# A change to a kernel

A Trainium2 kernel in raw Bass for eight cores. Each change is traced through the code before it is run; then its result is given, and at the end why.

## The inputs

The reference program's inputs, by name, type and shape, before any split over the cores:

~~~text
x: float32 [4, 512, 512]
ctx_1024: float32 [4, 512, 256]
fside_BxSx2_0: float32 [4, 512, 2]
L0_xattn_Wq: float32 [512, 512]
L0_xattn_Wkv: float32 [256, 1024]
L0_xattn_Wout: float32 [512, 512]
L0_xattn_bout: float32 [512]
L0_ffn_w1: float32 [2048, 512]
L0_ffn_w2: float32 [512, 2048]
L0_ffn_gamma: float32 [512]
~~~

## The kernel

This version passes the check below. Parts that the changes do not touch are left out, as marked.

~~~python
from contextlib import ExitStack
import math
import numpy as np
import concourse.bass as bass
from concourse import mybir
F32 = mybir.dt.float32
BF16 = mybir.dt.bfloat16
ALU = mybir.AluOpType
ACT = mybir.ActivationFunctionType
AX = mybir.AxisListType
CORES = 8
P = 128
B, N, DIM = 4, 512, 512
CTX = 256
HEADS, HD = 32, 16
HIDDEN = 2048
SHARES = CORES // B
KEYS = N
QUERIES = N // SHARES
SPAN = KEYS + QUERIES
KT, QT = KEYS // P, QUERIES // P
TILES = KT + QT
CH, CCH, HCH = DIM // P, CTX // P, HIDDEN // P
HPC = P // HD
GH = 4
GROUPS = HEADS // GH
SLOTS = GROUPS
PARTS, TERMS = 3, 6
Q_PART, K_PART = (0, 0, 0, 1, 1, 2), (0, 1, 2, 0, 1, 0)
ROWS = TERMS * HD
MROWS = 2 * GH
A_TILES = GH * QT
PAIRED = 2
OCH = (GROUPS - PAIRED) // 2
W_LOADS = (0, 2048, 4096, 5120, 6144, 8192), (0, 2048, 4096, 6144, 8192)
SUM_PIECE = 1024
SUM_PIECES = CH * HIDDEN // SUM_PIECE
SUM1_SLOTS, SUM2_SLOTS = (2, 3), (5, 6, 9, 10, 13, 14, 17, 18)
TOTAL_GROUPS = (1, 5)
CUTS = {(3, 3): (0,), (3, 5): (1,), (4, 3): (2,), (5, 3): (3,), (5, 5): (4,), (6, 7): (5, 6, 7)}
LAST_CUTS = 8, 9
VECTOR_CUTS, SIGNED = 10, 6
EARLY = 4
START_FILLERS = 11
QUARTERS = 4
QUARTER = HIDDEN // QUARTERS
QUANTIZED = ({"vector": (0,), "gpsimd": (1, 2, 3)}, {"vector": (0, 1), "gpsimd": (2, 3)})
SCALE = 1.0 / math.sqrt(HD)
FREQS = [float(np.float32(10000.0) ** np.float32(-i / 4)) for i in range(4)]
ROUND = 12582912.0
TWO_PI_HI = 6.28125
TWO_PI_LO = 2 * math.pi - TWO_PI_HI
PI_F32 = 3.1415925
LN_EPS = 1e-5
RMS_EPS = 1e-6
class Room:
    def __init__(self, free):
        self.free, self.at = free, 0
    def take(self, *shape):
        size = math.prod(shape)
        piece = self.free[:, self.at:self.at + size]
        self.at += size
        if len(shape) == 1:
            return piece
        names = "abcd"[:len(shape)]
        return piece.rearrange(f"p ({' '.join(names)}) -> p {' '.join(names)}", **dict(zip(names, shape)))
def build(nc, A):
    out_dram = nc.dram_tensor("out_dram", (OCH, 2 * GH, 2, HD, QUERIES), F32, kind="Internal").ap()
    with ExitStack() as ctx:
        sb = lambda name, shape, dt=F32: ctx.enter_context(nc.sbuf_tensor(name, shape, dt))
        ps = lambda name, banks=1: ctx.enter_context(nc.psum_tensor(name, [P, banks * 512], F32))
        sem = nc.alloc_semaphore
# ... lines 73 to 76 left out
        x_in = sb("x_in", [P, QT, DIM])
# ... lines 78 to 89 left out
        k_t = sb("k_t", [P, SLOTS, GH, KEYS], BF16)
        v = sb("v", [P, KT, HEADS, 2 * HD])
        weights = sb("weights", [P, KT, GH * QUERIES])
        selector = sb("selector", [P, GH])
# ... lines 94 to 108 left out
        w_mean = sb("w_mean", [P, 2])
        w_scale = sb("w_scale", [P, 2])
        early = Room(tern[:, :, :].rearrange("p m c -> p (m c)").bitcast(F32))
        wq = early.take(CH, DIM)
        wk = early.take(CCH, DIM)
        wv = early.take(CCH, DIM)
        ctx_t = early.take(CCH, KEYS)
        x_t = early.take(CH, QUERIES)
# ... lines 117 to 127 left out
        rot = roped.take(3, SPAN)
        rot_b = roped.take(2, SPAN)
        parts = roped.take(2 * PARTS * SPAN // 2).bitcast(BF16).rearrange("p (u r t) -> p u r t", u=2, r=PARTS)
# ... lines 131 to 153 left out
        LATE_PIECES = -(-late.at // SUM_PIECE)
        ps_a = [ps("ps_a0"), ps("ps_a1")]
        ps_b = [ps("ps_b0", 2), ps("ps_b1", 2)]
        ps_t = ps("ps_t")
        ps_o = ps("ps_o")
        pos_landed, wk_landed, ctx_landed = sem("pos_landed"), sem("wk_landed"), sem("ctx_landed")
        x_landed = [sem(f"x_landed{n}") for n in range(QT)]
        wq_landed, wv_landed, wout_landed, const_landed = sem("wq_landed"), sem("wv_landed"), sem("wout_landed"), sem("const_landed")
        w_landed = [[sem(f"w_landed{m}_{c}") for c in range(len(W_LOADS[m]) - 1)] for m in range(2)]
        pool_step, consts_made, chain = sem("pool_step"), sem("consts_made"), sem("chain")
        angles_done, sines, trig_spread, trig_turned, tables = sem("angles_done"), sem("sines"), sem("trig_spread"), sem("trig_turned"), sem("tables")
        var_done, rstd_done, xn_done, xn_turned, xt_done = sem("var_done"), sem("rstd_done"), sem("xn_done"), sem("xn_turned"), sem("xt_done")
        k_done, q_done, v_done, v_copied = sem("k_done"), sem("q_done"), sem("v_done"), sem("v_copied")
        k_roped, q_roped, added = sem("k_roped"), sem("q_roped"), sem("added")
        first_added, first_high, first_rest = sem("first_added"), sem("first_high"), sem("first_rest")
        first_mid, first_low = sem("first_mid"), sem("first_low")
        high_done, mid_done = sem("high_done"), sem("mid_done")
        rest_done, low_done = [[sem(f"{name}{c}") for c in range(CH)] for name in ("rest_done", "low_done")]
        w_summed1, w_summed2, w_total_in, w_total, w_scaled = sem("w_summed1"), sem("w_summed2"), sem("w_total_in"), sem("w_total"), sem("w_scaled")
        filler_made = sem("filler_made")
        pool_made = sem("pool_made")
        w_rounded, signs_made, cut_made = sem("w_rounded"), sem("signs_made"), sem("cut_made")
        selector_made, first_selector, selectors, v_ones = sem("selector_made"), sem("first_selector"), sem("selectors"), sem("v_ones")
        qk_landed = [sem(f"qk_landed{c}") for c in range(CH)]
        a_done, a_taken = sem("a_done"), sem("a_taken")
        neg_high, neg_ready, neg_turned, neg_copied = sem("neg_high"), sem("neg_ready"), sem("neg_turned"), sem("neg_copied")
# ... lines 180 to 195 left out
        CHUNK_MOVED = 16 * 2 * TERMS
# ... lines 197 to 200 left out
        with nc.Block() as block:
            @block.sync
            def _(sp):
                def move_keys(c, part):
                    for term in range(TERMS):
                        if K_PART[term] == part:
                            sp.dma_start(k_t[term_rows(term), 2 * c:2 * c + 2, :, :].rearrange("d g h t -> d (g h) t"),
                                         parts[:, c % 2, part, 0:KEYS]).then_inc(qk_landed[c], 16)
                def move_queries(c, part):
                    for term in range(TERMS):
                        if Q_PART[term] == part:
                            sp.dma_start(q_t[term_rows(term), 2 * c:2 * c + 2, :, :].rearrange("d g h t -> d (g h) t"),
                                         parts[:, c % 2, part, KEYS:SPAN]).then_inc(qk_landed[c], 16)
                def move_first(k, part):
                    sp.wait_ge((first_high, first_mid, first_low)[part], k + 1)
                    (move_keys, move_queries)[k](0, part)
                def move_part(c, part):
                    if part == 0:
                        sp.wait_ge(high_done, c)
                    elif part == 1:
                        sp.wait_ge(mid_done, c)
                    else:
                        sp.wait_ge(low_done[c], 1)
                    move_keys(c, part)
                    move_queries(c, part)
                def load_w(m, c):
                    first, end = W_LOADS[m][c], W_LOADS[m][c + 1]
                    at = P * (m * CH * HIDDEN + first)
                    sp.dma_start(w_raw[:, m, first:end], A["w"][at:at + P * (end - first)].rearrange("(p k) -> p k", p=P)).then_inc(w_landed[m][c], 16)
                def store_out(g):
                    sp.wait_ge(o_copied, g + 1)
                    sp.dma_start(out_dram[g // 2, GH * (g % 2):GH * (g % 2) + GH].rearrange("h e d t -> (h e d) t"), o_sb[:, g % 2, :]).then_inc(o_stored[g], 16)
                def load_out(c):
                    for g in (2 * c, 2 * c + 1):
                        sp.wait_ge(o_stored[g], 16)
                    for e, to in ((0, o_t), (1, sums_t)):
                        sp.dma_start(to[:, c, :], out_dram[c, :, e, :, :]).then_inc(o_landed[c], 16)
                sp.dma_start(pos, A["pos"]).then_inc(pos_landed, 16)
                sp.dma_start(wk, A["wk"]).then_inc(wk_landed, 16)
                sp.dma_start(ctx_t, A["ctx_t"]).then_inc(ctx_landed, 16)
                for n in range(QT):
                    sp.dma_start(x_in[:, n, :], A["x"][n]).then_inc(x_landed[n], 16)
                sp.dma_start(wq, A["wq"]).then_inc(wq_landed, 16)
                sp.dma_start(wv, A["wv"]).then_inc(wv_landed, 16)
                load_w(0, 0)
                sp.wait_ge(first_selector, 1)
                sp.dma_start(k_t[ROWS:ROWS + MROWS, 1:SLOTS, :, :].rearrange("p s h k -> p s (h k)"),
                             k_t[ROWS:ROWS + MROWS, 0, :, :].rearrange("p h k -> p (h k)").unsqueeze(1).broadcast_to([MROWS, SLOTS - 1, GH * KEYS])
                             ).then_inc(selectors, 16)
                for k in range(2):
                    for part in range(PARTS):
                        move_first(k, part)
                load_w(0, 1)
                move_part(1, 0)
                load_w(0, 2)
                move_part(1, 1)
                load_w(0, 3)
                move_part(1, 2)
                load_w(0, 4)
                move_part(2, 0)
                move_part(2, 1)
                load_w(1, 0)
                move_part(2, 2)
                for part in range(PARTS):
                    move_part(3, part)
                for c in (2, 3):
                    sp.wait_ge(qk_landed[c], CHUNK_MOVED)
                for piece in range(1, len(W_LOADS[1]) - 1):
                    load_w(1, piece)
# ... lines 270 to 280 left out
                for n in range(QT):
                    sp.wait_ge(y_done, n + 1)
                    sp.dma_start(A["out"][n], y[:, n, :]).then_inc(y_stored, 16)
                sp.wait_ge(y_stored, 16 * QT)
            @block.tensor
            def _(pe):
                def fill(bank):
                    pe.matmul(bank, filler[:, 0:P], filler[:, :], start=True, stop=True)
                def project_k(c):
                    if c == 0:
                        pe.wait_ge(wk_landed, 16)
                        pe.wait_ge(ctx_landed, 16)
                    if c >= 2:
                        pe.wait_ge(k_roped, c - 1)
                    for cc in range(CCH):
                        mm = pe.matmul(ps_b[c % 2][:, 0:KEYS], wk[:, cc, bass.ts(c, P)], ctx_t[:, cc, :], start=(cc == 0), stop=(cc == CCH - 1))
                    mm.then_inc(k_done, 1)
                def project_q(c, rows=range(CH)):
                    if c == 0:
                        pe.wait_ge(wq_landed, 16)
                        pe.wait_ge(xt_done, QT)
                    if c >= 2:
                        pe.wait_ge(q_roped, c - 1)
                    for cc in rows:
                        mm = pe.matmul(ps_b[c % 2][:, KEYS:SPAN], wq[:, cc, bass.ts(c, P)], x_t[:, cc, :], start=(cc == 0), stop=(cc == CH - 1))
                    if cc == CH - 1:
                        mm.then_inc(q_done, 1)
                def project_v(kt, halves=range(2)):
                    if kt == 0:
                        pe.wait_ge(wv_landed, 16)
                        pe.wait_ge(tables, 3)
                    if kt >= 2:
                        pe.wait_ge(v_copied, kt - 1)
                    for half in halves:
                        cols = bass.ts(half, DIM // 2)
                        for cc in range(CCH):
                            mm = pe.matmul(v_bank(kt)[:, cols], ctx_t[:, cc, bass.ts(kt, P)], wv[:, cc, cols], start=(cc == 0), stop=(cc == CCH - 1))
                    if half == 1:
                        mm.then_inc(v_done, 1)
# ... lines 320 to 327 left out
                def turn_x(n):
                    pe.wait_ge(xn_done, n + 1)
                    for c in range(CH):
                        tr = pe.transpose(xt_bank(n)[:, bass.ts(c, P)], xn[:, n, bass.ts(c, P)], ident[:, :])
                    tr.then_inc(xn_turned, 1)
                def logits_a(g, n):
                    if n == 0:
                        pe.wait_ge(qk_landed[g // 2], CHUNK_MOVED)
                    k = A_TILES * g + n
                    if k == 0:
                        pe.wait_ge(tables, 2)
                    if k >= 2:
                        pe.wait_ge(a_taken, k - 1)
                    h, t = n // QT, n % QT
                    pe.matmul(ps_a[k % 2][:, :], q_t[0:ROWS, g % SLOTS, h, bass.ts(t, P)], k_t[0:ROWS, g % SLOTS, h, :],
                              start=True, stop=True).then_inc(a_done, 1)
                def turn_max(g):
                    pe.wait_ge(neg_ready, g + 1)
                    if g == 0:
                        pe.wait_ge(consts_made, 2)
                        pe.wait_ge(v_copied, KT - 1)
                    if g > 0:
                        pe.wait_ge(neg_copied, g)
                    if g - 2 in TOTAL_GROUPS:
                        pe.wait_ge(w_scaled, TOTAL_GROUPS.index(g - 2) + 1)
                    rows = ps_t[ROWS:ROWS + MROWS, 0:QUERIES // 2].bitcast(BF16)
                    for t in range(QT):
                        tr = pe.transpose(rows[:, bass.ts(t, P)], neg_parts[:, g, t, :, :].rearrange("p h e -> p (h e)"), ident_bf[:, :])
                    tr.then_inc(neg_turned, 1)
                def logits_b(g, kt):
                    k = KT * g + kt
                    if k == 0:
                        pe.wait_ge(first_selector, 1)
                    if k < 2:
                        pe.wait_ge(k_roped, CH - 1 + k)
                        pe.wait_ge(q_roped, CH - 1 + k)
                    if k == 0:
                        pe.wait_ge(neg_copied, 1)
                    elif kt == 0:
                        pe.wait_ge(neg_copied, g + 1)
                        if g == 1:
                            pe.wait_ge(selectors, 16)
                    if k >= 2:
                        pe.wait_ge(exp_done, k - 1)
                    for h in range(GH):
                        mm = pe.matmul(ps_b[k % 2][:, bass.ts(h, QUERIES)], k_t[0:ROWS + MROWS, g % SLOTS, h, bass.ts(kt, P)],
                                       q_t[0:ROWS + MROWS, g % SLOTS, h, :], start=True, stop=True)
                    mm.then_inc(b_done, 1)
                def values(g, kt):
                    if g == 0 and kt == 0:
                        pe.wait_ge(v_ones, 1)
                        pe.wait_ge(v_copied, KT)
                    if kt == 0 and g > 0:
# ... lines 381 to 409 left out
                def project_last(n):
                    pe.wait_ge(scaled_last, n + 1)
                    pe.matmul(ps_a[n][:, :], o_last[:, bass.ts(n, P)], wout_last[:, :], start=False, stop=True).then_inc(wo_done, 1)
# ... lines 413 to 444 left out
                def second_layer(n, part):
# ... lines 446 to 454 left out
                    if part == QUARTERS - 1:
                        mm.then_inc(y_summed, 1)
                pe.wait_ge(filler_made, 1)
                for _ in range(START_FILLERS):
                    fill(ps_b[1][:, 0:512])
                turn_tables()
                project_k(0)
                for n in range(QT):
                    turn_x(n)
                project_k(1)
                project_q(0)
                project_q(1)
                project_v(0)
                project_k(2)
                project_q(2)
                project_k(3)
                project_v(1)
                project_v(2, (0,))
                logits_a(0, 0)
                logits_a(0, 1)
                for n in range(2, A_TILES):
                    if n < 6:
                        project_q(3, (n - 2,))
                    if n == 6:
                        project_v(2, (1,))
                    logits_a(0, n)
                project_v(3)
                turn_max(0)
                for n in range(A_TILES):
                    logits_a(1, n)
                    if n in (1, 3, 5):
                        logits_b(0, n // 2)
# ... lines 487 to 545 left out
            def _(act):
                def sum_piece(c):
                    if c * SUM_PIECE in W_LOADS[0]:
                        act.wait_ge(w_landed[0][W_LOADS[0].index(c * SUM_PIECE)], 16)
                    if c > 0:
                        act.wait_ge(w_summed1, c)
                    act.activation(junk[:, 0:SUM_PIECE], w_raw[:, 0, bass.ts(c, SUM_PIECE)], ACT.Abs, accum_out=w_sums1[:, c:c + 1]).then_inc(w_summed1, 1)
# ... lines 553 to 560 left out
                def sign_piece(k):
                    act.wait_ge(pool_made, k + 1)
                    piece = tern[:, 1, bass.ts(k - SUM_PIECES, SUM_PIECE)]
                    act.activation(piece, piece, ACT.Sign).then_inc(signs_made, 1)
                def copy_xt(n):
                    act.wait_ge(xn_turned, n + 1)
                    act.activation(x_t[:, :, bass.ts(n, P)], xt_bank(n).rearrange("p (c t) -> p c t", t=P), ACT.Copy).then_inc(xt_done, 1)
                def copy_v(kt):
                    act.wait_ge(v_done, kt + 1)
                    act.activation(v[:, kt, :, 0:HD], v_bank(kt)[:, :].rearrange("p (h d) -> p h d", d=HD), ACT.Copy).then_inc(v_copied, 1)
                def first_parts(k, cols, part):
                    act.wait_ge((first_added, first_rest)[part], k + 1)
                    act.activation(parts[:, 0, part, cols], rot[:, 0, cols], ACT.Copy).then_inc((first_high, first_mid)[part], 1)
                def high(c):
                    act.wait_ge(added, c)
                    if c >= 2:
                        act.wait_ge(qk_landed[c - 2], CHUNK_MOVED)
                    act.activation(parts[:, c % 2, 0, :], rot_of[c], ACT.Copy).then_inc(high_done, 1)
                def middle(c):
                    act.wait_ge(rest_done[c], 1)
                    act.activation(parts[:, c % 2, 1, :], rot_of[c], ACT.Copy).then_inc(mid_done, 1)
                def copy_max(g):
                    act.wait_ge(neg_turned, g + 1)
                    rows = ps_t[ROWS:ROWS + MROWS, 0:QUERIES // 2].bitcast(BF16)
                    act.activation(q_t[ROWS:ROWS + MROWS, g, :, :], rows.unsqueeze(1).broadcast_to([MROWS, GH, QUERIES]), ACT.Copy).then_inc(neg_copied, 1)
# ... lines 586 to 590 left out
                def exponent(g, kt):
                    act.wait_ge(b_done, KT * g + kt + 1)
                    if g == 0 and kt == 0:
                        act.wait_ge(q_roped, CH)
                    if g > 0:
                        act.wait_ge(pv_done, KT * (g - 1) + kt + 1)
                    act.activation(weights[:, kt, :], ps_b[kt % 2][:, :], ACT.Exp, scale=SCALE).then_inc(exp_done, 1)
                def copy_q(n):
                    act.wait_ge(q_turned, n + 1)
                    act.activation(q_int_t[:, n, :, :].rearrange("p c t -> p (c t)"), (ps_t, ps_o)[n][:, 0:DIM // 2].bitcast(BF16), ACT.Copy).then_inc(q_copied, 1)
# ... lines 601 to 604 left out
                def copy_x1(n):
                    act.wait_ge(centered_done, n + 1)
                    act.activation(x1[:, n, :], ps_a[n][:, :], ACT.Copy).then_inc(x1_copied, 1)
                def copy_h(n, part):
                    act.wait_ge(h_turned, QUARTERS * n + part + 1)
                    act.activation(h_int_t[:, n, bass.ts(part, QUARTER // P), :].rearrange("p c t -> p (c t)"), h_bank(n, part).bitcast(BF16), ACT.Copy).then_inc(h_copied, 1)
                act.wait_ge(angles_done, 1)
                act.activation(trig.rearrange("p k t f -> p (k t f)"), angle.rearrange("p k t f -> p (k t f)"), ACT.Sin).then_inc(sines, 1)
                act.activation(table_warmer[:, 0:1], angle[:, 0, 0, 0:1], ACT.Exp)
                act.wait_ge(selector_made, 3)
                act.activation(k_t[ROWS:P, 0, :, :], selector[ROWS:P, :].unsqueeze(2).broadcast_to([P - ROWS, GH, KEYS]), ACT.Copy).then_inc(first_selector, 1)
                act.wait_ge(trig_turned, 1)
                for k in range(2):
                    act.activation(trig_t[:, k, 0:KEYS], ps_a[k][:, :], ACT.Copy).then_inc(tables, 1)
                act.activation(trig_t[:, :, KEYS:SPAN], ps_o[:, :].rearrange("p (k t) -> p k t", k=2), ACT.Copy).then_inc(tables, 1)
                for n in range(QT):
                    copy_xt(n)
                for k, cols in ((0, slice(0, KEYS)), (1, slice(KEYS, SPAN))):
                    for part in range(2):
                        first_parts(k, cols, part)
                copy_v(0)
                high(1)
                sum_piece(0)
                sum_piece(1)
                middle(1)
                sum_piece(2)
                copy_v(1)
                sum_piece(3)
                high(2)
                sum_piece(4)
                copy_v(2)
                middle(2)
                copy_max(0)
                sum_piece(5)
                for slot in range(KT * GROUPS):
                    g, kt = slot // KT, slot % KT
                    exponent(g, kt)
# ... lines 642 to 675 left out
            def _(dve):
# ... lines 677 to 708 left out
                def layernorm(n):
                    dve.wait_ge(rstd_done, n + 1)
                    dve.tensor_scalar(xn[:, n, :], x_in[:, n, :], mean_var[:, n, 0:1], rstd[:, n:n + 1], ALU.subtract, ALU.mult).then_inc(xn_done, 1)
                def rotate(c, at, width, source_done, done):
                    u, cols = c % 2, slice(at, at + width)
                    dve.wait_ge(source_done, c + 1)
                    dve.tensor_tensor(rot_of[c][:, cols], ps_b[u][:, cols], trig_t[:, 1, cols], ALU.mult)
                    for e in range(2):
                        to, other = slice(64 * e, 64 * e + 64), slice(64 - 64 * e, 128 - 64 * e)
                        ins = dve.tensor_tensor(rot_b[to, u, cols], ps_b[u][other, cols], trig_t[to, 0, cols], ALU.mult)
                    ins.then_inc(done, 1)
                def rotate_k(c):
                    if c == 2:
                        dve.wait_ge(first_low, 2)
                    if c == 3:
                        dve.wait_ge(added, 1)
                    rotate(c, 0, KEYS, k_done, k_roped)
                def rotate_q(c):
                    rotate(c, KEYS, QUERIES, q_done, q_roped)
                def first_sum(k, cols):
                    dve.wait_ge((k_roped, q_roped)[k], 1)
                    dve.tensor_tensor(rot[:, 0, cols], rot[:, 0, cols], rot_b[:, 0, cols], ALU.add).then_inc(first_added, 1)
                def first_remainder(k, cols):
                    dve.wait_ge(first_high, k + 1)
                    dve.tensor_tensor(rot[:, 0, cols], rot[:, 0, cols], parts[:, 0, 0, cols], ALU.subtract).then_inc(first_rest, 1)
                def first_lowest(k, cols):
                    dve.wait_ge(first_mid, k + 1)
                    dve.tensor_tensor(parts[:, 0, 2, cols], rot[:, 0, cols], parts[:, 0, 1, cols], ALU.subtract).then_inc(first_low, 1)
                def take_max(g, n):
                    k = A_TILES * g + n
                    dve.wait_ge(a_done, k + 1)
                    dve.tensor_reduce(neg_max[:, g, n:n + 1], ps_a[k % 2][:, :], AX.X, ALU.max, negate=True).then_inc(a_taken, 1)
                def maxima(g):
                    return neg_max[:, g, :].rearrange("p (h t) -> p h t", h=GH)
                def max_part(g, e):
                    return neg_parts[:, g, :, :, e].rearrange("p t h -> p h t")
                def split_high(g):
                    dve.wait_ge(a_taken, A_TILES * (g + 1))
                    dve.tensor_copy(max_part(g, 0), maxima(g)).then_inc(neg_high, 1)
                def split_low(g):
                    dve.wait_ge(neg_high, g + 1)
                    dve.tensor_tensor(max_part(g, 1), maxima(g), max_part(g, 0), ALU.subtract).then_inc(neg_ready, 1)
# ... lines 751 to 765 left out
                def cut_pieces(g, n):
                    for k in CUTS.get((g, n), ()):
                        cut_piece(k)
                def invert(c, t):
                    dve.wait_ge(o_landed[c], 32)
                    dve.reciprocal(sums_t[:, c, bass.ts(t, P)], sums_t[:, c, bass.ts(t, P)]).then_inc(inverted, 1)
                def scale(c):
                    dve.wait_ge(inverted, QT * (c + 1))
                    dve.tensor_tensor(o_t[:, c, :], o_t[:, c, :], sums_t[:, c, :], ALU.mult).then_inc(scaled, 1)
# ... lines 775 to 836 left out
                for n in range(QT):
                    layernorm(n)
                dve.wait_ge(tables, 3)
                keys, queries = slice(0, KEYS), slice(KEYS, SPAN)
                rotate_k(0)
                first_sum(0, keys)
                rotate_k(1)
                first_remainder(0, keys)
                rotate_q(0)
                first_sum(1, queries)
                first_lowest(0, keys)
                first_remainder(1, queries)
                rotate_q(1)
                first_lowest(1, queries)
                rotate_k(2)
                rotate_q(2)
                rotate_k(3)
                for n in range(A_TILES):
                    take_max(0, n)
                split_high(0)
                split_low(0)
                rotate_q(3)
                for n in range(A_TILES):
# ... lines 860 to 902 left out
            def _(pool):
                def inverse_root(n):
                    pool.wait_ge(var_done, n + 1)
                    pool.tensor_tensor(rstd[:, n:n + 1], var_eps[:, n:n + 1], minus_half[:, :], ALU.pow).then_inc(rstd_done, 1)
                def add(c):
                    pool.wait_ge(k_roped, c + 1)
                    pool.wait_ge(q_roped, c + 1)
                    pool.tensor_tensor(rot_of[c], rot_of[c], rot_b[:, c % 2, :], ALU.add).then_inc(added, 1)
                def rest(c):
                    pool.wait_ge(high_done, c)
                    pool.tensor_tensor(rot_of[c], rot_of[c], parts[:, c % 2, 0, :], ALU.subtract).then_inc(rest_done[c], 1)
                def low(c):
                    pool.wait_ge(mid_done, c)
                    pool.tensor_tensor(parts[:, c % 2, 2, :], rot_of[c], parts[:, c % 2, 1, :], ALU.subtract).then_inc(low_done[c], 1)
                def round_piece(m, c):
                    if c == 0:
                        pool.wait_ge(w_scaled, m + 1)
                    piece = w_raw[:, m, bass.ts(c, SUM_PIECE)]
                    pool.tensor_scalar(piece, piece, w_scale[:, m:m + 1], ROUND, ALU.mult, ALU.add).then_inc(w_rounded, 1)
# ... lines 922 to 948 left out
                pool.wait_ge(consts_made, 1)
                pool.tensor_scalar(ident_bf[:, :], ident[:, :], 1.0, None, ALU.mult).then_inc(consts_made, 1)
                own = selector[:, :]
                pool.memset(own, 1.0).then_inc(selector_made, 1)
                pool.wait_ge(selector_made, 1)
                pool.affine_select(out=own, in_=own, compare_op=ALU.is_ge, fill=0.0, base=-ROWS,
                                   pattern=[[-2, GH]], channel_multiplier=1).then_inc(selector_made, 1)
                pool.wait_ge(selector_made, 2)
                pool.affine_select(out=own, in_=own, compare_op=ALU.is_ge, fill=0.0, base=ROWS + 1,
                                   pattern=[[2, GH]], channel_multiplier=-1).then_inc(selector_made, 1)
                for n in range(QT):
                    inverse_root(n)
                pool.memset(shift[:, :, :], 0.0).then_inc(shift_made, 1)
                pool.wait_ge(shift_made, 1)
                for which, first in ((0, HD), (1, 0)):
                    moves = shift[:, which, :].rearrange("p (h e d) -> p h e d", h=GH, e=2)[:, :, which, :]
                    pool.affine_select(out=moves, in_=moves, compare_op=ALU.not_equal, fill=1.0, base=-first,
                                       pattern=[[-2 * HD, GH], [-1, HD]], channel_multiplier=1).then_inc(shift_made, 1)
                pool.memset(row_picks[:, :, :], 1.0).then_inc(rows_picked, 1)
                pool.wait_ge(rows_picked, 1)
                pool.affine_select(out=row_picks[:, :, :], in_=row_picks[:, :, :], compare_op=ALU.is_ge, fill=0.0, base=0,
                                   pattern=[[-2 * HD, GH], [-HD, PAIRED]], channel_multiplier=1).then_inc(rows_picked, 1)
                pool.wait_ge(rows_picked, 2)
                pool.affine_select(out=row_picks[:, :, :], in_=row_picks[:, :, :], compare_op=ALU.is_ge, fill=0.0, base=HD - 1,
                                   pattern=[[2 * HD, GH], [HD, PAIRED]], channel_multiplier=-1).then_inc(rows_picked, 1)
                pool.memset(ones[:, :], 1.0)
                pool.memset(v[:, :, :, HD:2 * HD], 1.0).then_inc(v_ones, 1)
                for c in range(1, CH):
                    add(c)
                    rest(c)
                    low(c)
                for m in range(2):
                    for c in range(SUM_PIECES):
                        round_piece(m, c)
                        if (m, c) == (1, SUM_PIECES - 1):
# ... lines 984 to 992 left out
INPUTS = ("x", "ctx_t", "pos", "wq", "wk", "wv", "wout", "wout_last", "bout", "w", "gamma")
def kernel(x, ctx_1024, fside_BxSx2_0, L0_xattn_Wq, L0_xattn_Wkv, L0_xattn_Wout, L0_xattn_bout,
           L0_ffn_w1, L0_ffn_w2, L0_ffn_gamma):
    import concourse.bacc as bacc
    from concourse.bass_utils import run_bass_kernel_spmd
    order = np.arange(DIM).reshape(CH, HPC, 2, 4, 2).transpose(0, 4, 2, 3, 1).reshape(-1)
    rows = lambda w, c: np.ascontiguousarray(w.reshape(c, P, -1).transpose(1, 0, 2))
    x, context, places = np.asarray(x), np.asarray(ctx_1024), np.asarray(fside_BxSx2_0)
    wkv = np.asarray(L0_xattn_Wkv)
    projection = np.asarray(L0_xattn_Wout)
    last = projection[OCH * P:].reshape(PAIRED, GH, HD, DIM).transpose(1, 0, 2, 3)
    both = [rows(np.asarray(L0_ffn_w1).T, CH).reshape(P, -1), rows(np.asarray(L0_ffn_w2).T, HCH).reshape(P, -1)]
    shared = {
        "wq": rows(np.asarray(L0_xattn_Wq)[:, order], CH),
        "wk": rows(wkv[:, :DIM][:, order], CCH),
        "wv": rows(wkv[:, DIM:], CCH),
        "wout": rows(projection[:OCH * P], OCH),
        "wout_last": np.ascontiguousarray(last).reshape(P, DIM),
# ... lines 1011 to 1016 left out
    for core in range(CORES):
        b, own = core // SHARES, slice(QUERIES * (core % SHARES), QUERIES * (core % SHARES + 1))
# ... lines 1019 to 1025 left out
    A = {name: nc.dram_tensor("in_" + name, in_maps[0]["in_" + name].shape, F32, kind="ExternalInput").ap() for name in INPUTS}
    A["out"] = nc.dram_tensor("out", (QT, P, DIM), F32, kind="ExternalOutput").ap()
# ... lines 1028 to 1031 left out
~~~

## The check

Each version is built for the chip and then run in the instruction-level simulator with its race detector on. The run must end, and the outputs must be finite and agree with the reference within bounds. A version can fail by a data race, a semaphore race, a deadlock, NaN or inf, wrong values, a read of memory that it has not written, or a refusal by the build. The simulator fills memory that was never written with NaN and refuses most reads of bytes that still belong to an earlier tile.

## Change 1, to the kernel above

~~~diff
--- before.py
+++ after.py
@@ -29,13 +29,14 @@
 Q_PART, K_PART = (0, 0, 0, 1, 1, 2), (0, 1, 2, 0, 1, 0)
 ROWS = TERMS * HD
 MROWS = 2 * GH
+TWO_ONES = float(np.array([0x3F803F80], np.uint32).view(np.float32)[0])
 A_TILES = GH * QT
 PAIRED = 2
 OCH = (GROUPS - PAIRED) // 2
-W_LOADS = (0, 2048, 4096, 5120, 6144, 8192), (0, 2048, 4096, 6144, 8192)
+W_LOADS = tuple(range(0, 8193, 1024)), (0, 2048, 4096, 6144, 8192)
 SUM_PIECE = 1024
 SUM_PIECES = CH * HIDDEN // SUM_PIECE
-SUM1_SLOTS, SUM2_SLOTS = (2, 3), (5, 6, 9, 10, 13, 14, 17, 18)
+SUM1_SLOTS, SUM2_SLOTS = (1, 3), (5, 6, 9, 10, 13, 14, 17, 18)
 TOTAL_GROUPS = (1, 5)
 CUTS = {(3, 3): (0,), (3, 5): (1,), (4, 3): (2,), (5, 3): (3,), (5, 5): (4,), (6, 7): (5, 6, 7)}
 LAST_CUTS = 8, 9
@@ -109,8 +110,8 @@
         w_mean = sb("w_mean", [P, 2])
         w_scale = sb("w_scale", [P, 2])
         early = Room(tern[:, :, :].rearrange("p m c -> p (m c)").bitcast(F32))
-        wq = early.take(CH, DIM)
-        wk = early.take(CCH, DIM)
+        wq = early.take(CH, CH, P)
+        wk = early.take(CH, CCH, P)
         wv = early.take(CCH, DIM)
         ctx_t = early.take(CCH, KEYS)
         x_t = early.take(CH, QUERIES)
@@ -156,24 +157,25 @@
         ps_b = [ps("ps_b0", 2), ps("ps_b1", 2)]
         ps_t = ps("ps_t")
         ps_o = ps("ps_o")
-        pos_landed, wk_landed, ctx_landed = sem("pos_landed"), sem("wk_landed"), sem("ctx_landed")
+        pos_landed, ctx_landed = sem("pos_landed"), sem("ctx_landed")
+        wk_landed, wq_landed = [[sem(f"{name}_landed{c}") for c in range(CH - 1)] for name in ("wk", "wq")]
         x_landed = [sem(f"x_landed{n}") for n in range(QT)]
-        wq_landed, wv_landed, wout_landed, const_landed = sem("wq_landed"), sem("wv_landed"), sem("wout_landed"), sem("const_landed")
+        wv_landed, wout_landed, const_landed = sem("wv_landed"), sem("wout_landed"), sem("const_landed")
         w_landed = [[sem(f"w_landed{m}_{c}") for c in range(len(W_LOADS[m]) - 1)] for m in range(2)]
         pool_step, consts_made, chain = sem("pool_step"), sem("consts_made"), sem("chain")
         angles_done, sines, trig_spread, trig_turned, tables = sem("angles_done"), sem("sines"), sem("trig_spread"), sem("trig_turned"), sem("tables")
         var_done, rstd_done, xn_done, xn_turned, xt_done = sem("var_done"), sem("rstd_done"), sem("xn_done"), sem("xn_turned"), sem("xt_done")
         k_done, q_done, v_done, v_copied = sem("k_done"), sem("q_done"), sem("v_done"), sem("v_copied")
         k_roped, q_roped, added = sem("k_roped"), sem("q_roped"), sem("added")
-        first_added, first_high, first_rest = sem("first_added"), sem("first_high"), sem("first_rest")
-        first_mid, first_low = sem("first_mid"), sem("first_low")
+        first_added, first_high, first_rest, first_mid, first_low = [[sem(f"{name}_{of}") for of in ("keys", "queries")]
+                                                                     for name in ("first_added", "first_high", "first_rest", "first_mid", "first_low")]
         high_done, mid_done = sem("high_done"), sem("mid_done")
         rest_done, low_done = [[sem(f"{name}{c}") for c in range(CH)] for name in ("rest_done", "low_done")]
         w_summed1, w_summed2, w_total_in, w_total, w_scaled = sem("w_summed1"), sem("w_summed2"), sem("w_total_in"), sem("w_total"), sem("w_scaled")
         filler_made = sem("filler_made")
         pool_made = sem("pool_made")
         w_rounded, signs_made, cut_made = sem("w_rounded"), sem("signs_made"), sem("cut_made")
-        selector_made, first_selector, selectors, v_ones = sem("selector_made"), sem("first_selector"), sem("selectors"), sem("v_ones")
+        selector_made, selectors, v_ones = sem("selector_made"), sem("selectors"), sem("v_ones")
         qk_landed = [sem(f"qk_landed{c}") for c in range(CH)]
         a_done, a_taken = sem("a_done"), sem("a_taken")
         neg_high, neg_ready, neg_turned, neg_copied = sem("neg_high"), sem("neg_ready"), sem("neg_turned"), sem("neg_copied")
@@ -211,8 +213,11 @@
                         if Q_PART[term] == part:
                             sp.dma_start(q_t[term_rows(term), 2 * c:2 * c + 2, :, :].rearrange("d g h t -> d (g h) t"),
                                          parts[:, c % 2, part, KEYS:SPAN]).then_inc(qk_landed[c], 16)
+                def load_projections(first, end):
+                    for to, name, landed in ((wk, "wk", wk_landed), (wq, "wq", wq_landed)):
+                        sp.dma_start(to[:, first:end, :, :], A[name][first:end].rearrange("c p i m -> p c i m")).then_inc(landed[first], 16)
                 def move_first(k, part):
-                    sp.wait_ge((first_high, first_mid, first_low)[part], k + 1)
+                    sp.wait_ge((first_high, first_mid, first_low)[part][k], 1)
                     (move_keys, move_queries)[k](0, part)
                 def move_part(c, part):
                     if part == 0:
@@ -236,30 +241,31 @@
                     for e, to in ((0, o_t), (1, sums_t)):
                         sp.dma_start(to[:, c, :], out_dram[c, :, e, :, :]).then_inc(o_landed[c], 16)
                 sp.dma_start(pos, A["pos"]).then_inc(pos_landed, 16)
-                sp.dma_start(wk, A["wk"]).then_inc(wk_landed, 16)
+                for n in range(QT):
+                    sp.dma_start(x_in[:, n, :], A["x"][n]).then_inc(x_landed[n], 16)
                 sp.dma_start(ctx_t, A["ctx_t"]).then_inc(ctx_landed, 16)
-                for n in range(QT):
-                    sp.dma_start(x_in[:, n, :], A["x"][n]).then_inc(x_landed[n], 16)
-                sp.dma_start(wq, A["wq"]).then_inc(wq_landed, 16)
+                for c in range(2):
+                    load_projections(c, c + 1)
                 sp.dma_start(wv, A["wv"]).then_inc(wv_landed, 16)
+                load_projections(2, CH)
                 load_w(0, 0)
-                sp.wait_ge(first_selector, 1)
-                sp.dma_start(k_t[ROWS:ROWS + MROWS, 1:SLOTS, :, :].rearrange("p s h k -> p s (h k)"),
-                             k_t[ROWS:ROWS + MROWS, 0, :, :].rearrange("p h k -> p (h k)").unsqueeze(1).broadcast_to([MROWS, SLOTS - 1, GH * KEYS])
-                             ).then_inc(selectors, 16)
-                for k in range(2):
-                    for part in range(PARTS):
-                        move_first(k, part)
+                move_first(0, 0)
                 load_w(0, 1)
+                move_first(0, 1)
+                move_first(0, 2)
+                load_w(0, 2)
+                for part in range(PARTS):
+                    move_first(1, part)
+                for piece in (3, 4, 5):
+                    load_w(0, piece)
                 move_part(1, 0)
-                load_w(0, 2)
+                load_w(0, 6)
                 move_part(1, 1)
-                load_w(0, 3)
+                load_w(0, 7)
                 move_part(1, 2)
-                load_w(0, 4)
                 move_part(2, 0)
+                load_w(1, 0)
                 move_part(2, 1)
-                load_w(1, 0)
                 move_part(2, 2)
                 for part in range(PARTS):
                     move_part(3, part)
@@ -288,25 +294,27 @@
                     pe.matmul(bank, filler[:, 0:P], filler[:, :], start=True, stop=True)
                 def project_k(c):
                     if c == 0:
-                        pe.wait_ge(wk_landed, 16)
                         pe.wait_ge(ctx_landed, 16)
+                    if c < CH - 1:
+                        pe.wait_ge(wk_landed[c], 16)
                     if c >= 2:
                         pe.wait_ge(k_roped, c - 1)
                     for cc in range(CCH):
-                        mm = pe.matmul(ps_b[c % 2][:, 0:KEYS], wk[:, cc, bass.ts(c, P)], ctx_t[:, cc, :], start=(cc == 0), stop=(cc == CCH - 1))
+                        mm = pe.matmul(ps_b[c % 2][:, 0:KEYS], wk[:, c, cc, :], ctx_t[:, cc, :], start=(cc == 0), stop=(cc == CCH - 1))
                     mm.then_inc(k_done, 1)
                 def project_q(c, rows=range(CH)):
                     if c == 0:
-                        pe.wait_ge(wq_landed, 16)
                         pe.wait_ge(xt_done, QT)
+                    if c < CH - 1:
+                        pe.wait_ge(wq_landed[c], 16)
                     if c >= 2:
                         pe.wait_ge(q_roped, c - 1)
                     for cc in rows:
-                        mm = pe.matmul(ps_b[c % 2][:, KEYS:SPAN], wq[:, cc, bass.ts(c, P)], x_t[:, cc, :], start=(cc == 0), stop=(cc == CH - 1))
+                        mm = pe.matmul(ps_b[c % 2][:, KEYS:SPAN], wq[:, c, cc, :], x_t[:, cc, :], start=(cc == 0), stop=(cc == CH - 1))
                     if cc == CH - 1:
                         mm.then_inc(q_done, 1)
                 def project_v(kt, halves=range(2)):
-                    if kt == 0:
+                    if kt == 0 and halves[0] == 0:
                         pe.wait_ge(wv_landed, 16)
                         pe.wait_ge(tables, 3)
                     if kt >= 2:
@@ -356,8 +364,8 @@
                     tr.then_inc(neg_turned, 1)
                 def logits_b(g, kt):
                     k = KT * g + kt
-                    if k == 0:
-                        pe.wait_ge(first_selector, 1)
+                    if kt == 0:
+                        pe.wait_ge(selectors, g + 1)
                     if k < 2:
                         pe.wait_ge(k_roped, CH - 1 + k)
                         pe.wait_ge(q_roped, CH - 1 + k)
@@ -365,8 +373,6 @@
                         pe.wait_ge(neg_copied, 1)
                     elif kt == 0:
                         pe.wait_ge(neg_copied, g + 1)
-                        if g == 1:
-                            pe.wait_ge(selectors, 16)
                     if k >= 2:
                         pe.wait_ge(exp_done, k - 1)
                     for h in range(GH):
@@ -461,25 +467,21 @@
                 project_k(0)
                 for n in range(QT):
                     turn_x(n)
+                project_q(0)
                 project_k(1)
-                project_q(0)
                 project_q(1)
-                project_v(0)
                 project_k(2)
                 project_q(2)
                 project_k(3)
-                project_v(1)
-                project_v(2, (0,))
                 logits_a(0, 0)
                 logits_a(0, 1)
-                for n in range(2, A_TILES):
-                    if n < 6:
-                        project_q(3, (n - 2,))
-                    if n == 6:
-                        project_v(2, (1,))
-                    logits_a(0, n)
-                project_v(3)
+                project_q(3)
+                for kt in range(KT - 1):
+                    for half in range(2):
+                        project_v(kt, (half,))
+                        logits_a(0, 2 + 2 * kt + half)
                 turn_max(0)
+                project_v(KT - 1)
                 for n in range(A_TILES):
                     logits_a(1, n)
                     if n in (1, 3, 5):
@@ -569,8 +571,8 @@
                     act.wait_ge(v_done, kt + 1)
                     act.activation(v[:, kt, :, 0:HD], v_bank(kt)[:, :].rearrange("p (h d) -> p h d", d=HD), ACT.Copy).then_inc(v_copied, 1)
                 def first_parts(k, cols, part):
-                    act.wait_ge((first_added, first_rest)[part], k + 1)
-                    act.activation(parts[:, 0, part, cols], rot[:, 0, cols], ACT.Copy).then_inc((first_high, first_mid)[part], 1)
+                    act.wait_ge((first_added, first_rest)[part][k], 1)
+                    act.activation(parts[:, 0, part, cols], rot[:, 0, cols], ACT.Copy).then_inc((first_high, first_mid)[part][k], 1)
                 def high(c):
                     act.wait_ge(added, c)
                     if c >= 2:
@@ -611,31 +613,30 @@
                 act.wait_ge(angles_done, 1)
                 act.activation(trig.rearrange("p k t f -> p (k t f)"), angle.rearrange("p k t f -> p (k t f)"), ACT.Sin).then_inc(sines, 1)
                 act.activation(table_warmer[:, 0:1], angle[:, 0, 0, 0:1], ACT.Exp)
-                act.wait_ge(selector_made, 3)
-                act.activation(k_t[ROWS:P, 0, :, :], selector[ROWS:P, :].unsqueeze(2).broadcast_to([P - ROWS, GH, KEYS]), ACT.Copy).then_inc(first_selector, 1)
                 act.wait_ge(trig_turned, 1)
                 for k in range(2):
                     act.activation(trig_t[:, k, 0:KEYS], ps_a[k][:, :], ACT.Copy).then_inc(tables, 1)
                 act.activation(trig_t[:, :, KEYS:SPAN], ps_o[:, :].rearrange("p (k t) -> p k t", k=2), ACT.Copy).then_inc(tables, 1)
                 for n in range(QT):
                     copy_xt(n)
-                for k, cols in ((0, slice(0, KEYS)), (1, slice(KEYS, SPAN))):
-                    for part in range(2):
-                        first_parts(k, cols, part)
+                first_parts(0, slice(0, KEYS), 0)
+                first_parts(0, slice(0, KEYS), 1)
+                sum_piece(0)
+                first_parts(1, slice(KEYS, SPAN), 0)
+                first_parts(1, slice(KEYS, SPAN), 1)
+                sum_piece(1)
+                sum_piece(2)
+                high(1)
+                sum_piece(3)
+                middle(1)
+                sum_piece(4)
                 copy_v(0)
-                high(1)
-                sum_piece(0)
-                sum_piece(1)
-                middle(1)
-                sum_piece(2)
                 copy_v(1)
-                sum_piece(3)
                 high(2)
-                sum_piece(4)
+                sum_piece(5)
                 copy_v(2)
+                copy_max(0)
                 middle(2)
-                copy_max(0)
-                sum_piece(5)
                 for slot in range(KT * GROUPS):
                     g, kt = slot // KT, slot % KT
                     exponent(g, kt)
@@ -719,21 +720,22 @@
                     ins.then_inc(done, 1)
                 def rotate_k(c):
                     if c == 2:
-                        dve.wait_ge(first_low, 2)
+                        for of in range(2):
+                            dve.wait_ge(first_low[of], 1)
                     if c == 3:
                         dve.wait_ge(added, 1)
                     rotate(c, 0, KEYS, k_done, k_roped)
                 def rotate_q(c):
                     rotate(c, KEYS, QUERIES, q_done, q_roped)
-                def first_sum(k, cols):
-                    dve.wait_ge((k_roped, q_roped)[k], 1)
-                    dve.tensor_tensor(rot[:, 0, cols], rot[:, 0, cols], rot_b[:, 0, cols], ALU.add).then_inc(first_added, 1)
-                def first_remainder(k, cols):
-                    dve.wait_ge(first_high, k + 1)
-                    dve.tensor_tensor(rot[:, 0, cols], rot[:, 0, cols], parts[:, 0, 0, cols], ALU.subtract).then_inc(first_rest, 1)
-                def first_lowest(k, cols):
-                    dve.wait_ge(first_mid, k + 1)
-                    dve.tensor_tensor(parts[:, 0, 2, cols], rot[:, 0, cols], parts[:, 0, 1, cols], ALU.subtract).then_inc(first_low, 1)
+                def first_sum():
+                    dve.wait_ge(k_roped, 1)
+                    dve.tensor_tensor(rot[:, 0, 0:KEYS], rot[:, 0, 0:KEYS], rot_b[:, 0, 0:KEYS], ALU.add).then_inc(first_added[0], 1)
+                def first_remainder():
+                    dve.wait_ge(first_high[0], 1)
+                    dve.tensor_tensor(rot[:, 0, 0:KEYS], rot[:, 0, 0:KEYS], parts[:, 0, 0, 0:KEYS], ALU.subtract).then_inc(first_rest[0], 1)
+                def first_lowest():
+                    dve.wait_ge(first_mid[0], 1)
+                    dve.tensor_tensor(parts[:, 0, 2, 0:KEYS], rot[:, 0, 0:KEYS], parts[:, 0, 1, 0:KEYS], ALU.subtract).then_inc(first_low[0], 1)
                 def take_max(g, n):
                     k = A_TILES * g + n
                     dve.wait_ge(a_done, k + 1)
@@ -837,22 +839,19 @@
                 for n in range(QT):
                     layernorm(n)
                 dve.wait_ge(tables, 3)
-                keys, queries = slice(0, KEYS), slice(KEYS, SPAN)
                 rotate_k(0)
-                first_sum(0, keys)
+                first_sum()
+                first_remainder()
+                rotate_q(0)
+                first_lowest()
                 rotate_k(1)
-                first_remainder(0, keys)
-                rotate_q(0)
-                first_sum(1, queries)
-                first_lowest(0, keys)
-                first_remainder(1, queries)
                 rotate_q(1)
-                first_lowest(1, queries)
                 rotate_k(2)
                 rotate_q(2)
-                rotate_k(3)
                 for n in range(A_TILES):
                     take_max(0, n)
+                    if n == 1:
+                        rotate_k(3)
                 split_high(0)
                 split_low(0)
                 rotate_q(3)
@@ -908,6 +907,20 @@
                     pool.wait_ge(k_roped, c + 1)
                     pool.wait_ge(q_roped, c + 1)
                     pool.tensor_tensor(rot_of[c], rot_of[c], rot_b[:, c % 2, :], ALU.add).then_inc(added, 1)
+                def first_queries():
+                    cols = slice(KEYS, SPAN)
+                    pool.wait_ge(q_roped, 1)
+                    pool.tensor_tensor(rot[:, 0, cols], rot[:, 0, cols], rot_b[:, 0, cols], ALU.add).then_inc(first_added[1], 1)
+                    pool.wait_ge(first_high[1], 1)
+                    pool.tensor_tensor(rot[:, 0, cols], rot[:, 0, cols], parts[:, 0, 0, cols], ALU.subtract).then_inc(first_rest[1], 1)
+                    pool.wait_ge(first_mid[1], 1)
+                    pool.tensor_tensor(parts[:, 0, 2, cols], rot[:, 0, cols], parts[:, 0, 1, cols], ALU.subtract).then_inc(first_low[1], 1)
+                def write_selector(g, last, count):
+                    pool.wait_ge(last, count)
+                    own = selector[ROWS:P, :].unsqueeze(2).broadcast_to([P - ROWS, GH, KEYS // 2])
+                    pool.tensor_scalar(k_t[ROWS:P, g, :, :].rearrange("p h t -> p (h t)").bitcast(F32).rearrange("p (h t) -> p h t", h=GH),
+                                       own, TWO_ONES, None, ALU.mult).then_inc(selectors, 1)
+                    pool.wait_ge(selectors, g + 1)
                 def rest(c):
                     pool.wait_ge(high_done, c)
                     pool.tensor_tensor(rot_of[c], rot_of[c], parts[:, c % 2, 0, :], ALU.subtract).then_inc(rest_done[c], 1)
@@ -956,8 +969,13 @@
                 pool.wait_ge(selector_made, 2)
                 pool.affine_select(out=own, in_=own, compare_op=ALU.is_ge, fill=0.0, base=ROWS + 1,
                                    pattern=[[2, GH]], channel_multiplier=-1).then_inc(selector_made, 1)
+                write_selector(0, selector_made, 3)
                 for n in range(QT):
                     inverse_root(n)
+                pool.memset(v[:, :, :, HD:2 * HD], 1.0).then_inc(v_ones, 1)
+                write_selector(1, v_ones, 1)
+                first_queries()
+                write_selector(2, first_low[1], 1)
                 pool.memset(shift[:, :, :], 0.0).then_inc(shift_made, 1)
                 pool.wait_ge(shift_made, 1)
                 for which, first in ((0, HD), (1, 0)):
@@ -972,11 +990,12 @@
                 pool.affine_select(out=row_picks[:, :, :], in_=row_picks[:, :, :], compare_op=ALU.is_ge, fill=0.0, base=HD - 1,
                                    pattern=[[2 * HD, GH], [HD, PAIRED]], channel_multiplier=-1).then_inc(rows_picked, 1)
                 pool.memset(ones[:, :], 1.0)
-                pool.memset(v[:, :, :, HD:2 * HD], 1.0).then_inc(v_ones, 1)
                 for c in range(1, CH):
                     add(c)
                     rest(c)
                     low(c)
+                    for g in ((3,), (4, 5), (6, 7))[c - 1]:
+                        write_selector(g, low_done[c], 1)
                 for m in range(2):
                     for c in range(SUM_PIECES):
                         round_piece(m, c)
@@ -997,14 +1016,15 @@
     from concourse.bass_utils import run_bass_kernel_spmd
     order = np.arange(DIM).reshape(CH, HPC, 2, 4, 2).transpose(0, 4, 2, 3, 1).reshape(-1)
     rows = lambda w, c: np.ascontiguousarray(w.reshape(c, P, -1).transpose(1, 0, 2))
+    chunks = lambda w, c: np.ascontiguousarray(w.reshape(c, P, CH, P).transpose(2, 1, 0, 3))
     x, context, places = np.asarray(x), np.asarray(ctx_1024), np.asarray(fside_BxSx2_0)
     wkv = np.asarray(L0_xattn_Wkv)
     projection = np.asarray(L0_xattn_Wout)
     last = projection[OCH * P:].reshape(PAIRED, GH, HD, DIM).transpose(1, 0, 2, 3)
     both = [rows(np.asarray(L0_ffn_w1).T, CH).reshape(P, -1), rows(np.asarray(L0_ffn_w2).T, HCH).reshape(P, -1)]
     shared = {
-        "wq": rows(np.asarray(L0_xattn_Wq)[:, order], CH),
-        "wk": rows(wkv[:, :DIM][:, order], CCH),
+        "wq": chunks(np.asarray(L0_xattn_Wq)[:, order], CH),
+        "wk": chunks(wkv[:, :DIM][:, order], CCH),
         "wv": rows(wkv[:, DIM:], CCH),
         "wout": rows(projection[:OCH * P], OCH),
         "wout_last": np.ascontiguousarray(last).reshape(P, DIM),
~~~

### Trace

1. The hunks, in diff order.
 - Constants: `TWO_ONES` is new. `W_LOADS[0]` becomes eight pieces of 1024. `SUM1_SLOTS` becomes (1, 3).
 - `wq` and `wk` become chunk-major views in the `early` room.
 - Semaphores: three each for wk and wq, a keys/queries pair for each `first_*`, and `first_selector` is gone.
 - SP: loads are reordered, the selector DMA is removed, and `load_w` calls move.
 - PE: projections use the new views and waits. `logits_b` waits on `selectors`. `project_v` is interleaved with `logits_a`.
 - ACT: the selector copy is removed, and sums and parts are reordered.
 - DVE: the first chunk's query part leaves, and `rotate_k(3)` follows `take_max(0, 1)`.
 - Pool: `first_queries` and `write_selector` are added, and the `v` memset moves up.
 - Host: wq and wk are laid out by `chunks`.

2. Do the projection views hold the right numbers? `chunks` maps w[cc, p, c, m] to [c, p, cc, m]. The load rearranges `"c p i m -> p c i m"`, so `wk[:, c, cc, :]` is rows 128cc+p and columns 128c+m, the old slice. Sizes: wq 4·4·128 = 2048 words, wk 4·2·128 = 1024, both equal to the old takes, so `wv`, `ctx_t` and `x_t` do not move. The final load covers chunks 2 and 3 and increments `landed[2]`. `project_k(2)` and `project_q(2)` wait on it, and chunk 3 follows them on PE. One DMA feeds each of these semaphores, so 16 means all of it has landed.

3. Is the new selector write exact and legal? `k_t[ROWS:P, g]` has 4·512 = 2048 bf16, or 1024 fp32 words, viewed as [32, 4, 256]. `own` is broadcast to [32, 4, 256]. The selector holds 0 or 1. 1·`TWO_ONES` is the word 0x3F803F80, two bf16 ones, with no rounding; 0 gives two zeros. Both operands are in SBUF, start at partition 96, and the same Q7 cores read and write. The Trainium skill's GPSIMD page says consecutive Pool instructions do not order different cores; here `pool.wait_ge(selector_made, 3)` precedes the first reader anyway.

4. Who meets `selectors`? Pool alone increments it, by 1, in order g = 0..7: 0, then 1, then 2 after `first_low[1]`, 3 after `low(1)`, 4 and 5 after `low(2)`, 6 and 7 after `low(3)`. Each call waits for g+1 before the next. `logits_b(g, 0)` waits g+1, so slot g is written; the later kt follow on PE. Key moves use rows below 96, so they share no bytes with rows 96–127. The old DMA wait at g == 1 is replaced by value 2.

5. Chunk 0's queries on Pool. `pool.wait_ge(q_roped, 1)` covers DVE's `rot` and `rot_b` writes. The first subtraction waits `first_high[1]`, whose ACT copy waited `first_added[1]`; the last waits `first_mid[1]`, whose copy waited `first_rest[1]`. Thus Pool's own read-after-write pairs pass through semaphores. For keys the chain is the same between DVE and ACT, with `first_sum` waiting `k_roped` 1.

6. Can a later rotation overwrite this? `rotate_k(2)` waits both `first_low[of]` at 1, which covers the last Pool and DVE reads of `rot[:, 0]` and `rot_b[:, 0]`. `rotate_q(2)` and `rotate_k(3)` follow on DVE. `rotate_k(1)` uses u = 1, still untouched. `rotate_k(3)` also waits `added` 1, the end of the read of `rot_b[:, 1]`. `high(2)` writes `parts[:, 0]` only after `qk_landed[0]` reaches 16·2·6 = 192, all twelve moves.

7. PSUM. `project_q(0)` writes columns 512:768, the second bank of `ps_b[0]`, while DVE may read keys in the first; banks differ. `project_q(3)` waits `q_roped` 2, inherited from its `c >= 2` line. `logits_b(0, 0)` needs `k_roped` and `q_roped` 3, and kt = 1 needs 4. `logits_a(0, 0)` waits `tables` 2 for `ps_a`. `project_v(0, (0,))` still waits `tables` 3, and its second half follows on PE. The `v_bank` line is left out; `turn_max(0)` waits `v_copied` 3, and the order of `project_v(3)` after it adds no access unless that bank is `ps_t`. With alternate banks, as the `kt - 1` wait implies, kt = 3 shares with kt = 1, whose copy its `v_copied` 2 covers.

8. Logits trips: n = 0 and 1, then 2 + 2·kt + half gives 2..7, eight in all. A half-bank `start=True` clears bits only after the other half's group has stopped, as the PSUM page's zero-region rule allows, since no later matmul accumulates there.

9. Does a cycle arise? ACT runs `first_parts(0, …)`, then `sum_piece(0)`, whose load has no wait. Piece 1 is loaded after `first_high[0]`, piece 2 after `first_low[0]`. DVE reaches that after `rotate_q(0)`, which needs `project_q(0)`, which needs `xt_done` 2, already past on ACT. Then `first_parts(1, …)` trades with Pool. SP sends the query parts and pieces 3, 4, 5, so `sum_piece(3)` before `middle(1)` has its bytes. Pieces 6 and 7 follow `high_done` 1 and `mid_done` 1.

10. The next stretch: PE needs `qk_landed[0]` for `logits_a(0, 0)`. DVE takes n = 0 and 1; `rotate_k(3)` needs `added` 1, and Pool reaches `add(1)` after its mask writes. `project_k(3)` is already issued. `project_v(2)` needs `copy_v(0)`, which ACT does after `middle(1)` and `sum_piece(4)`. `high(2)` needs `added` 2: Pool passes `low(1)` and slot 3, and `k_roped`, `q_roped` 3 came before `take_max`. `copy_v(2)`, `turn_max(0)`, `copy_max(0)`, then `middle(2)` on `rest_done[2]`: each producer lies ahead. `exponent(0, 0)` needs `q_roped` 4, from `rotate_q(3)` after `split_low(0)`. No cycle is left.

11. Early overwrites. `load_w(1, 0)` moves ahead of the wait for `mid_done` 2, leaving `high_done` 2 and `low_done[1]`. `sum_piece(0)` writes `junk` sooner. The backing stores of `roped` and `junk` are left out, so overlap cannot be decided. `high_done` 2 does follow the table copies, the x transposes and rotations 0–2. The earlier `v` memset still follows `inverse_root`, and in the old code only Pool-local waits lie between the new place and the old one.

12. Semaphore totals: the printed ones grow by 11, to about 88; hidden ones cannot be counted. `sum_piece` finds each c·1024 in `W_LOADS[0]`, so pieces 0–7 each wait on their own load. The slot change only moves piece 6 earlier, and its load depends on `high_done` 1, already given.

13. Weighing: no printed line yields a failure. The riskiest new access is Pool's query split in `rot[:, 0]` beside DVE's reuse, closed by the loop over `first_low[of]` in `rotate_k(2)`. The remaining doubt is the hidden aliasing of step 11. The forecast is a pass.

Verdict before the run: it passes the check (chance of passing: 77 in 100).

### Result

The version passed the check. It also gave the right result on a Trainium2 chip.

## Why change 1 passed

A near version failed with a data race:

~~~text
RaceCondition: Serialization hazard (Pool instruction with Q7 core 0 reading SBUF partitions 96-111 then Pool instruction with Q7 core 6 reading SBUF partitions 96-111): the earlier instruction is Pool instruction #13 and engine Pool is only synchronized with Pool instructions through #12 when the current instruction issues; two Q7 cores both reading, or both writing, the same 16 SBUF partitions at the same time can corrupt data and hang the Pool engine (seen on trn2 hardware). Make the Pool engine wait for the earlier instruction's completion before it issues the current one.
Earlier instruction:
[cut]
~~~

From that version to this one:

~~~diff
--- before.py
+++ after.py
@@ -916,8 +916,10 @@
                     pool.wait_ge(first_mid[1], 1)
                     pool.tensor_tensor(parts[:, 0, 2, cols], rot[:, 0, cols], parts[:, 0, 1, cols], ALU.subtract).then_inc(first_low[1], 1)
-                def write_selector(g):
+                def write_selector(g, last, count):
+                    pool.wait_ge(last, count)
                     own = selector[ROWS:P, :].unsqueeze(2).broadcast_to([P - ROWS, GH, KEYS // 2])
                     pool.tensor_scalar(k_t[ROWS:P, g, :, :].rearrange("p h t -> p (h t)").bitcast(F32).rearrange("p (h t) -> p h t", h=GH),
                                        own, TWO_ONES, None, ALU.mult).then_inc(selectors, 1)
+                    pool.wait_ge(selectors, g + 1)
                 def rest(c):
                     pool.wait_ge(high_done, c)
@@ -968,12 +970,11 @@
                 pool.affine_select(out=own, in_=own, compare_op=ALU.is_ge, fill=0.0, base=ROWS + 1,
                                    pattern=[[2, GH]], channel_multiplier=-1).then_inc(selector_made, 1)
-                pool.wait_ge(selector_made, 3)
-                write_selector(0)
+                write_selector(0, selector_made, 3)
                 for n in range(QT):
                     inverse_root(n)
                 pool.memset(v[:, :, :, HD:2 * HD], 1.0).then_inc(v_ones, 1)
-                write_selector(1)
+                write_selector(1, v_ones, 1)
                 first_queries()
-                write_selector(2)
+                write_selector(2, first_low[1], 1)
                 pool.memset(shift[:, :, :], 0.0).then_inc(shift_made, 1)
                 pool.wait_ge(shift_made, 1)
@@ -995,5 +996,5 @@
                     low(c)
                     for g in ((3,), (4, 5), (6, 7))[c - 1]:
-                        write_selector(g)
+                        write_selector(g, low_done[c], 1)
                 for m in range(2):
                     for c in range(SUM_PIECES):
~~~

The weakest place is Pool's new `write_selector`. Its operands, `k_t[ROWS:P, g, :, :]` and `selector[ROWS:P, :]`, start at partition 96. The Q7 cores are counted from that start, so core 0 serves 96-111, which core 6 serves in any Pool instruction starting at 0. The message states the rule: two cores both reading, or both writing, the same 16 partitions need a completion wait. The Trainium skill's GPSIMD page says consecutive Pool instructions do not hold the cores back from each other.

This version waits on both sides. Before the write, `pool.wait_ge(last, count)` takes the preceding Pool work's completion: `selector_made` 3, `v_ones` 1, `first_low[1]` 1, or `low_done[c]` 1. After it, `pool.wait_ge(selectors, g + 1)` holds the next instruction. For g = 5 and 7 the preceding instruction is another `write_selector`, already waited for.

The near version had only the `selector_made` 3 wait, before slot 0, and none after any write. Its message puts core 0 first and core 6 second, both reading 96-111. The likely pair is `write_selector(0)` and then `inverse_root(0)`, which waits only `var_done`; the names were cut. The trailing wait closes that order. The leading waits close the reverse order, such as the `v` memset followed by slot 1, whose separate removal was not run. The old kernel wrote slot 0 with an ACT copy and filled slots 1 to 7 from it with one SP DMA, so no Pool instruction wrote these rows.

The trace in hindsight. The forecast was right. Step 4 came nearest: "Each call waits for g+1 before the next" quotes the deciding wait, but only as an ordering of selector slots. Step 3 raised unordered cores and checked one writer against its own reader. Neither asked which core serves 96-111 in the neighbouring instructions, so the real risk was closed without being named, and step 13 ranked another access riskiest. Recounted: 11 more semaphores, 88 printed, 192 for twelve moves, logits 2..7. Steps 7 and 11 rested on left-out `v_bank` and room lines, and step 4 on `term_rows`; the pass shows the simulator found no fault there.

To carry over. When a Pool compute instruction on operands starting at a nonzero partition is placed among instructions starting at 0, map each Q7 core to its partitions and check for a completion wait on both sides, even where the two share no data.
